# A change to a kernel

A Trainium2 kernel in raw Bass. Each change is traced through the code before it is run; then its result is given, and at the end why.

## The inputs

The reference program's inputs, by name, type and shape:

~~~text
x: float32 [6250, 256]
src: int32 [100000]
dst: int32 [100000]
L0_gnn_W1: float32 [256, 256]
L0_gnn_b1: float32 [256]
L0_gnn_W2: float32 [256, 256]
L0_gnn_b2: float32 [256]
L0_ffn_W_gat: float32 [256, 16]
L0_ffn_att_src: float32 [4, 4]
L0_ffn_att_dst: float32 [4, 4]
L0_ffn_b_gat: float32 [16]
L0_ffn_ln_gamma: float32 [16]
L0_ffn_ln_beta: float32 [16]
L0_ffn_W1: float32 [4, 256, 512]
L0_ffn_b1: float32 [4, 512]
L0_ffn_W2: float32 [4, 512, 256]
L0_ffn_b2: float32 [4, 256]
L0_ffn_edge_index: int32 [2, 131072]
~~~

## The kernel

This version passes the check below. Parts that the changes do not touch are left out, as marked.

~~~python
import concourse.bass as bass
from concourse import mybir
from contextlib import ExitStack
import itertools
F32, BF16, F16, I32 = mybir.dt.float32, mybir.dt.bfloat16, mybir.dt.float16, mybir.dt.int32
ALU = mybir.AluOpType
ACT = mybir.ActivationFunctionType
AX = mybir.AxisListType.X
RMAX = bass.bass_isa.ReduceOp.max
P = 128
N = 6250
D = 256
DC = D // P
NT = (N + P - 1) // P
# ... lines 15 to 21 left out
SETS = 4
# ... lines 23 to 25 left out
WIN = P
# ... lines 27 to 58 left out
def plan_layer1():
    build, apply, hist = {}, {}, {}
    step, chunk, done, closed = 0, 0, 0, {}
    free, current, queue = [0, 0], None, []
    for k in range(G1):
# ... lines 64 to 76 left out
        if current is None and queue and closed[queue[0]] < k:
            current, done = queue.pop(0), 0
# ... lines 79 to 94 left out
BUILD_IN, APPLY_IN, HIST_IN = plan_layer1()
# ... lines 96 to 101 left out
AGGC = N + WIN + (-(N + WIN)) % P
EF = 131072
FT = EF // P
HEADS, NE = 4, 4
# ... lines 106 to 108 left out
PIECES = 3
VAL = HE + HEADS
BT = 4
FG = FT // BT
ST = 2
TT = ST * BT
FSTEPS = FT // TT
STEPS = 76
FI = STEPS // SETS
FM = STEPS * ST
H0, H1 = 576, 800
# ... lines 120 to 127 stand in the diff
WORD = 0x40000000
EPS = 1e-5
# ... lines 130 to 132 left out
def program(nc, x, src, src_rest, dst, dst_rest, w1, b1, w2, b2, w_gat, att_src, att_dst, b_gat,
# ... lines 134 to 138 left out
    dest_tab = nc.dram_tensor("dest_tab", (AGGC, PIECES * 2 * HEADS), BF16).ap()
    yx_dram = nc.dram_tensor("yx_dram", (NT, P, (NE + 1) * D), F32).ap()
    held = []
    with ExitStack() as top:
# ... lines 143 to 173 left out
        node.update(e_self=sb("e_self", [P, NT, HEADS]), cnt=sb("same_cnt", [P, NT]),
                    top=node_part(4 * HEADS).rearrange("p (a b h) -> p a b h", a=2, b=2),
# ... lines 176 to 220 left out
        self.eng, self.sem, self.n = eng, sem, 0
# ... lines 222 to 243 left out
    def sem(name):
        held.append(nc.alloc_semaphore(name))
        return held[-1]
    return sem
class Sorter:
# ... lines 249 to 259 left out
    def vector_steps(self, dve):
# ... lines 261 to 267 left out
        def exchange(j):
            nonlocal count, cur
            lo, hi = halves(key[cur], j)
            to_lo, to_hi = halves(key[1 - cur], j)
            v.tensor_tensor(to_lo, lo, hi, ALU.min)
            v.tensor_tensor(to_hi, lo, hi, ALU.max).then_inc(self.stage_done, 1)
# ... lines 274 to 285 left out
        def change():
            nonlocal changes, cur, count
            dve.sem_inc(self.ready, 1)
# ... lines 289 to 297 left out
        for level in range(1, self.COL + 1):
# ... lines 299 to 303 left out
            elif level == self.COL - 1:
                lo, hi = halves(key[cur], level)
# ... lines 306 to 334 left out
    def before(self, n):
# ... lines 336 to 342 left out
def prologue(g, src, src_rest, dst, dst_rest):
    nc, x_sb, iota, ident = g["nc"], g["x_sb"], g["iota"], g["ident"]
    src_i, dst_left, nrel, row_i = g["src_i"], g["dst_left"], g["nrel"], g["row_i"]
    with ExitStack() as c:
        def sb(name, shape, dt=F32):
            return c.enter_context(nc.sbuf_tensor(name, shape, dt))
        sem = semaphores(nc, g["held"])
# ... lines 350 to 369 left out
        scale = sb("scale", [P, NT])
# ... lines 371 to 376 left out
        S = {n: sem("s_" + n) for n in names}
# ... lines 378 to 396 left out
        def _(pool):
# ... lines 398 to 416 left out
            first = dst_left[0:1, :]
# ... lines 418 to 535 left out
        def _(act):
            A = nc.scalar
# ... lines 538 to 563 left out
            for t in range(NT):
                if t % 3 == 2:
                    continue
                A.activation(x_sb[:, t, :], x_sb[:, t, :], ACT.Identity, bias=shift[:, t:t + 1],
                             scale=scale[:, t:t + 1]).then_inc(S["ta"], 1)
# ... lines 569 to 589 left out
        self.idx, self.gath, self.oh, self.summed, self.add, self.ch = (
            sem(f"left_{n}") for n in ("idx", "gath", "oh", "sum", "add", "ch"))
# ... lines 592 to 645 left out
def aggregate1(g):
    nc, agg, iota, row_i = g["nc"], g["agg"], g["iota"], g["row_i"]
    x_sb, a_buf, a_tab = g["x_sb"], g["a_buf"], g["a_tab"]
    with ExitStack() as c:
# ... lines 650 to 652 left out
        def sem(name):
            return sem_of(f"{name}_1")
# ... lines 655 to 671 left out
        cleared, applied, stored = sem("cleared"), sem("applied"), sem("stored")
# ... lines 673 to 694 left out
        def _(act):
            A = nc.scalar
# ... lines 697 to 797 left out
        def _(pe):
            t_ = nc.tensor
            for k in range(G1):
# ... lines 801 to 818 left out
                if k in APPLY_IN:
                    a, first, end = APPLY_IN[k]
# ... lines 821 to 839 left out
def transform(g):
# ... lines 841 to 845 left out
    with ExitStack() as c:
        sem = semaphores(nc, g["held"])
# ... lines 848 to 850 left out
        stored = sem("t_st")
# ... lines 852 to 871 left out
        def _(act):
            for t in range(NT):
                act.wait_ge(t_lin, t + 1)
                nc.scalar.activation(x_sb[:, t, :], lin[:, t % B, :], ACT.Relu,
                                     scale=g["rs_out"][:, t:t + 1]).then_inc(t_hid, 1)
# ... lines 877 to 889 left out
def aggregate2(g, node):
# ... lines 891 to 897 left out
    with ExitStack() as c:
# ... lines 899 to 901 left out
        def sem(name):
            return sem_of(f"{name}_2")
# ... lines 904 to 956 left out
        def _(act):
            A = nc.scalar
# ... lines 959 to 994 left out
        def _(dve):
# ... lines 996 to 1009 left out
            def unpack(step):
                word = sorter.result[:, :].bitcast(I32).rearrange("q (r p) -> q p r", p=P)
                spare = g["key"][0] if sorter.result is g["key"][1] else g["key"][1]
# ... lines 1013 to 1023 left out
                dve.sem_inc(hused, 2)
# ... lines 1025 to 1027 left out
                dve.sem_inc(s_row, 1)
# ... lines 1029 to 1038 left out
                dve.sem_inc(s_far, 1)
# ... lines 1040 to 1051 left out
            for k in range(G2 + 1):
                if k in apply_add_in:
# ... lines 1054 to 1056 left out
                    before = adds_before(k) - 1 - DC
                    for h in range(DC):
                        dve.wait_ge(added, before + h)
# ... lines 1060 to 1127 left out
def finish_nodes(g, node, node_tab, dest_tab, yx_dram, w_gat, att_src, att_dst, expert, expert_in):
# ... lines 1129 to 1135 left out
    with ExitStack() as c:
        def sb(name, shape, dt=F32):
            return c.enter_context(nc.sbuf_tensor(name, shape, dt))
        sem = semaphores(nc, g["held"])
# ... lines 1140 to 1149 left out
        real = sb("real", [P, 2])
        top = node["top"]
        z = sb("z_g", [P, NT, HEADS])
        spare = sb("spare_g", [P, PIECES * 2 * HEADS], BF16)
# ... lines 1154 to 1159 left out
        S = {n: sem("n_" + n) for n in
             ("w",
              "small",
              "ex",
              "mm",
# ... lines 1165 to 1172 left out
              "tr",
              "xt",
# ... lines 1175 to 1185 stand in the diff
            with nc.allow_non_contiguous_dma(reason="2048 biases, once"):
                sp.dma_start(expert["b1"][:, :], eb1.rearrange("e (c p) -> p (e c)", p=P)).then_inc(S["small"], 16)
            sp.dma_start(expert["b2"][:, :, :], eb2.partition_broadcast(P)).then_inc(S["small"], 16)
            for k in range(NB):
                t = (k + 1) * TB
                sp.wait_ge(S["x1"], t)
                sp.dma_start(yx_dram[k * TB:t, :, NE * D:(NE + 1) * D].rearrange("t p d -> p t d"),
# ... lines 1193 to 1199 stand in the diff
            sp.wait_ge(S["small"], 32)
            sp.wait_ge(S["x1st"], 16 * NB)
            sp.wait_ge(S["ex"], 16 * (NE + 1))
            sp.wait_ge(S["st"], 48)
        @b.gpsimd
        def _(pool):
            nc.gpsimd.memset(real[:, 0:1], 1.0).then_inc(S["real"], 1)
            pool.wait_ge(S["real"], 1)
# ... lines 1208 to 1216 stand in the diff
                                           top[:, 0, :, :].rearrange("p a h -> p (a h)"), P, RMAX).then_inc(S["all"], 1)
        @b.vector
# ... lines 1219 to 1225 stand in the diff
                step(v.tensor_copy(h[:, at, :], ps_h[k % 2][:, 0:TB * HE].rearrange("p (t v) -> p t v", t=TB)))
                dve.sem_inc(S["hc"], 1)
# ... lines 1228 to 1237 left out
            for k in range(NB):
                for t in range(k * TB, (k + 1) * TB + 2):
                    if t < (k + 1) * TB:
                        dve.wait_ge(S["mm"], t + 1)
# ... lines 1242 to 1254 left out
                dve.sem_inc(S["var"], 1)
# ... lines 1256 to 1260 left out
                dve.sem_inc(S["ab"], 1)
            features(NB - 2)
            features(NB - 1)
            dve.wait_ge(S["real"], 2)
# ... lines 1265 to 1271 left out
            dve.sem_inc(S["top"], 1)
            dve.wait_ge(S["all"], 1)
# ... lines 1274 to 1277 left out
            dve.sem_inc(S["tab"], 1)
# ... lines 1279 to 1281 left out
            dve.sem_inc(S["z"], 1)
# ... lines 1283 to 1287 left out
        def _(act):
            A = nc.scalar
            for k in range(NB + 1):
                if k >= 1:
                    for t in range((k - 1) * TB, k * TB):
                        act.wait_ge(S["tr"], t + 1)
                        A.activation(xt[:, :, t * P:(t + 1) * P],
                                     ps_t[t % 2][:, 0:D].rearrange("p (c n) -> p c n", c=DC), ACT.Copy).then_inc(S["xt"], 1)
                if k < NB:
                    at = slice(k * TB, (k + 1) * TB)
                    act.wait_ge(S["var"], k + 1)
                    A.activation(root[:, at], dev[:, at], ACT.Sqrt).then_inc(S["root"], 1)
                    act.wait_ge(S["ab"], k + 1)
                    for t in range(k * TB, (k + 1) * TB):
                        A.activation(xn[:, t % (2 * TB), :], x_sb[:, t, :], ACT.Identity, bias=shift[:, t:t + 1],
                                     scale=dev[:, t:t + 1]).then_inc(S["xn"], 1)
            act.wait_ge(S["z"], 1)
            A.activation(node["e_self"][:, :, :], z[:, :, :], ACT.Exp).then_inc(S["e"], 1)
        @b.tensor
        def _(pe):
            mm = nc.tensor.matmul
# ... lines 1309 to 1318 left out
            for k in range(NB + 1):
                if k < NB:
                    for t in range(k * TB, (k + 1) * TB):
# ... lines 1322 to 1326 left out
                        last.then_inc(S["mm"], 1)
# ... lines 1328 to 1341 left out
def own_guards(nc, held, node, ident, iota, tile_base, ed, node_tab, dest_tab):
    as_, ad, top = node["as_"], node["ad"], node["top"]
    with ExitStack() as c:
        def sb(name, shape, dt=F32):
            return c.enter_context(nc.sbuf_tensor(name, shape, dt))
        sem = semaphores(nc, held)
# ... lines 1348 to 1394 left out
        def _(act):
            def stage(k, L, n):
                act.wait_ge(L["max"], n + 1)
                nc.scalar.activation(idx[:, :], ed["src_i"][:, bass.ds(k * BT, BT)], ACT.Copy).then_inc(L["idx"], 1)
# ... lines 1399 to 1407 left out
        def _(dve):
# ... lines 1409 to 1430 left out
            with cond(dve):
# ... lines 1432 to 1434 left out
                dve.sem_inc(L["max"], 1)
                with dve.Fori(0, FG) as k:
                    terms(k, L)
                    v.tensor_copy(rel[:, :], ed["rel"][:, bass.ds(k * BT, BT)]).then_inc(L["rel"], 1)
                    w = dve.value_load(ed["win_i"][0:1, bass.ds(k, 1)], min_val=0, max_val=N)
                    maximum(k, L, k, w)
                with left(dve):
                    L = loops[1]
                    dve.sem_inc(L["max"], 1)
# ... lines 1444 to 1450 left out
                dve.sem_inc(g_fin, 1)
# ... lines 1452 to 1467 left out
                dve.sem_inc(g_z, 1)
# ... lines 1469 to 1499 left out
def gat_edges(nc, xt, node, ident, iota_bf, tile_base, ed, node_tab, dest_tab, yx_dram,
              b_gat, ln_gamma, ln_beta, expert, out):
    with ExitStack() as c:
# ... lines 1503 to 1506 left out
        def sem(name, ctx=c):
            return ctx.enter_context(nc.semaphore(name))
        sums = sb("sums", [PIECES * VAL, AGGC])
        y_keep = sb("y_keep", [P, KEEP, NE * D])
        hid = [sb(f"ehid{s}", [P, FC, P]) for s in range(2)]
        ps_h = [pb(f"ps_eh{s}") for s in range(2)]
        ps_y = [pb(f"ps_ey{s}") for s in range(2)]
# ... lines 1514 to 1519 stand in the diff
            win = [sb(f"ewin{s}", [P, ST, W], BF16, m) for s in range(SETS)]
# ... lines 1521 to 1528 left out
            y_sb = y_keep[:, KEEP - 1, :].rearrange("p (e d) -> p e d", e=NE)
# ... lines 1530 to 1532 left out
            S = {n: sem("e_" + n, m) for n in
                 ("id",
# ... lines 1535 to 1544 left out
                  "ev",
# ... lines 1546 to 1548 left out
                  "ymm",
                  "y",
                  "yst",
                  "yfree")}
            gath = [sem(f"e_gath{s}", m) for s in range(SETS)]
            winl = [sem(f"e_winl{s}", m) for s in range(SETS)]
            L = {n: sem("l_" + n, m) for n in
                 ("idx", "gath", "win", "oh", "t", "tcopy", "ad", "z", "e", "row", "val", "sum", "ev", "zc", "vc", "half")}
            b = m.enter_context(nc.Block())
# ... lines 1558 to 1571 stand in the diff
                        with sp.Fori(0, NT) as t:
                            sp.wait_ge(L["ev"], k * NT + t + 1)
                            for g in range(ST):
                                sp.dma_start(win[0][:, g, :], dest_tab[bass.ds(t * P, P), :]).then_inc(L["win"], 16)
            def gathers(s, done):
                for t in range(TT):
                    nc.gpsimd.indirect_dma_start(nrow[s][:, t, :], None, node_tab, bass.IndirectOffsetOnAxis(
                        ap=idx[s][:, t:t + 1], axis=0)).then_inc(done, 16)
            @b.gpsimd
            def _(pool):
                def body(i, steps):
                    for s in range(steps):
                        pool.wait_ge(S["idx"], i * SETS + s + 1)
                        pool.nop(nofuse=True)
                        gathers(s, gath[s])
# ... lines 1587 to 1595 left out
            def _(act):
                A = nc.scalar
                def stage(j, s, done):
                    A.activation(idx[s][:, :], ed["src_i"][:, bass.ds(j * TT, TT)], ACT.Copy).then_inc(done, 1)
                def windows(j, s):
                    for g in range(ST):
                        w = act.value_load(ed["win_i"][0:1, bass.ds(j * ST + g, 1)], min_val=0, max_val=N)
                        act.dma_start(win[s][:, g, :], dest_tab[bass.ds(w, WIN), :]).then_inc(winl[s], 16)
                def turned(j, s):
                    act.wait_ge(S["t"], j + 1)
                    act.wait_ge(S["ad"], j + SETS - 1)
                    A.activation(oh_t[s % 2][:, :, :].rearrange("p t e -> p (t e)"), ps_t[:, :],
                                 ACT.Copy).then_inc(S["tcopy"], 1)
                def weights(j, s):
                    act.wait_ge(S["z"], j + 2)
                    A.activation(val[s % 2][:, :, HE:VAL], z[s % 2][:, :, :], ACT.Exp).then_inc(S["e"], 1)
                def gelu(n, e):
                    act.wait_ge(S["h"], n + 1)
                    act.wait_ge(S["ymm"], n + 1)
                    for f in range(FC):
# ... lines 1616 to 1622 stand in the diff
                            act.wait_ge(S["row"], j + 1)
                            act.wait_ge(S["ad"], j + SETS)
# ... lines 1625 to 1631 stand in the diff
                            weights(j + 1, (s + 1) % SETS)
                for j in range(3):
                    stage(j, j, S["idx"])
                    windows(j, j)
# ... lines 1636 to 1644 stand in the diff
                        act.wait_ge(L["ev"], k * NT + 1)
                        stage(k, 0, L["idx"])
                        with act.Fori(0, NT) as t:
                            act.wait_ge(L["t"], k * NT + t + 1)
                            A.activation(oh_t[0][:, :, :].rearrange("p t e -> p (t e)"), ps_t[:, :],
                                         ACT.Copy).then_inc(L["tcopy"], 1)
                            act.wait_ge(L["z"], k * NT + t + 1)
                            A.activation(val[0][:, :, HE:VAL], z[0][:, :, :], ACT.Exp).then_inc(L["e"], 1)
            @b.vector
            def _(dve):
                v = nc.vector
                dve.sem_inc(S["y"], 2)
# ... lines 1657 to 1663 stand in the diff
                        last = v.tensor_scalar(oh[s][:, t, :], iota_bf[:, :], ed["rel"][:, bass.ds(j * TT + t, 1)], None,
                                               ALU.is_equal)
                    last.then_inc(S["oh"], 1)
                def exponents(s, chain, n, done):
# ... lines 1668 to 1678 left out
                    v.tensor_scalar(zz, zz, CAP, None, ALU.min).then_inc(done, 1)
                def weighted(s, chain, n, row, done):
# ... lines 1681 to 1693 left out
                    v.tensor_tensor(piece[h][:, :, 2, :], rest[:, :, :], piece[h][:, :, 1, :], ALU.subtract).then_inc(done, 1)
                row0 = {S["row"]: 2, L["row"]: 1}
                def evacuate(j, s):
                    dve.wait_ge(S["used"], j + SETS + 1)
                    for g in range(ST):
                        k = j * ST + g
                        dve.wait_ge(S["ev"], k + 2 * ST)
                        w = dve.value_load(ed["win_i"][0:1, bass.ds(k, 1)], min_val=0, max_val=N)
# ... lines 1702 to 1709 stand in the diff
                    else:
                        to = y_keep[:, bass.ds(tile - NOUT, 1), e * D:(e + 1) * D].rearrange("p a d -> p (a d)")
                    v.tensor_tensor(to, ps_y[e % 2][:, 0:D], b2[:, e, :], ALU.add).then_inc(S["y"], 1)
                def step_exponents(i, j, s):
# ... lines 1714 to 1720 stand in the diff
                        dve.wait_ge(S["used"], j + SETS - 1)
                        weighted(s, S["vch"], j, S["row"], S["val"])
                        if not last or s + 3 < SETS:
                            onehots(j + 3, (s + 3) % SETS)
                        if not first or s > 0:
# ... lines 1726 to 1750 stand in the diff
                    dve.sem_inc(L["ev"], 1)
                    with dve.Fori(0, FSTEPS) as k:
                        with dve.Fori(0, NT) as t:
                            n = k * NT + t
                            dve.wait_ge(L["ev"], n + 1)
                            v.tensor_scalar(left_rel[:, :], ed["left"][:, bass.ds(k * TT, TT)],
                                            tile_base[:, bass.ds(t, 1)], None, ALU.subtract).then_inc(L["oh"], 1)
# ... lines 1758 to 1773 left out
                            last.then_inc(L["ev"], 1)
            @b.tensor
            def _(pe):
                mm = nc.tensor.matmul
                pe.sem_inc(S["used"], SETS)
                pe.sem_inc(S["ad"], SETS)
                pe.sem_inc(S["tcopy"], 1)
                pe.sem_inc(S["hh"], 2)
                pe.sem_inc(S["ymm"], 2)
                def turn(s, done):
                    for t in range(TT):
                        last = nc.tensor.transpose(ps_t[:, t * P:(t + 1) * P], oh[s][:, t, :], ident_bf[:, :])
                    last.then_inc(done, 1)
                def destinations(s, half, done):
# ... lines 1788 to 1790 left out
                    last.then_inc(done, 1)
                def add_up(s, half, done):
# ... lines 1793 to 1797 left out
                    last.then_inc(done, 1)
# ... lines 1799 to 1802 left out
                def step_destinations(i, j, s):
                    pe.wait_ge(S["tcopy"], j + 2)
                    pe.wait_ge(winl[s], (i + 1) * (16 * ST))
                    pe.wait_ge(S["z"], j + 1)
                    destinations(s, s % 2, S["ad"])
                def step_sums(j, s):
                    pe.wait_ge(S["val"], j + 1)
                    pe.wait_ge(S["ev"], j * ST + ST)
                    add_up(s, s % 2, S["used"])
                def up(tile, n, e):
                    pe.wait_ge(S["hh"], n + 1)
                    for f in range(FC):
                        for h in range(DC):
                            last = mm(ps_h[e % 2][:, f * P:(f + 1) * P], w1[:, h, e, f * P:(f + 1) * P],
                                      xt[:, h, bass.ds(tile * P, P)], start=(h == 0), stop=(h == DC - 1), skip_group_check=True)
                    last.then_inc(S["h"], 1)
                def down(n, e):
                    pe.wait_ge(S["hh"], n + 3)
                    pe.wait_ge(S["y"], n + 1)
                    for f in range(FC):
# ... lines 1823 to 1850 stand in the diff
                        with pe.Fori(0, NT) as t:
                            n = k * NT + t
# ... lines 1853 to 1855 left out
                            pe.wait_ge(L["win"], (n + 1) * (16 * ST))
# ... lines 1857 to 1859 left out
        route(nc, c, sb, pb, sem, sums, xt, y_keep, hid, ps_h, ps_y, expert, ed["room"], node, ident, node_tab, yx_dram,
              b_gat, ln_gamma, ln_beta, out)
def route(nc, c, sb, pb, sem, sums, xt, y_keep, hid, ps_h, ps_y, expert, room, node, ident, node_tab, yx_dram,
          b_gat, ln_gamma, ln_beta, out):
# ... lines 1864 to 1869 stand in the diff
    w1, w2, b1, b2 = (expert[n] for n in ("w1", "w2", "b1", "b2"))
    S = sb("S", [P, NT, VAL])
# ... lines 1872 to 1878 left out
    gate = sb("r_gate", [P, NT, NE])
# ... lines 1880 to 1883 left out
    assert Q * TG == NOUT and TG * NX <= FA * P and FA <= NOUT + KEEP
    yx = [a.rearrange("p (a d) -> p a d", d=NX) for a in
          (xt_flat[:, 0:TG * NX], xt_flat[:, AGGC:AGGC + TG * NX], room[:, 0:TG * NX])]
    CUT = 9
    x_at = [a.rearrange("p (a d) -> p a d", d=D) for a in
            (xt_flat[:, TG * NX:TG * NX + CUT * D], xt_flat[:, AGGC + TG * NX:AGGC + TG * NX + CUT * D],
             room[:, TG * NX:TG * NX + (KEEP + NDIR - 2 * CUT) * D])]
    assert TG * NX + CUT * D <= FA * P and CUT <= KEEP <= 2 * CUT
# ... lines 1892 to 1897 left out
    r_par, r_ch, r_tr, r_red, r_act, r_actd = (sem(f"r_{n}") for n in ("parl", "ch", "tr", "red", "act", "actd"))
    r_in = [sem(f"r_in{s}") for s in range(F)]
# ... lines 1900 to 1913 stand in the diff
            done[0] += 1
            dve.wait_ge(r_ymm, n + 1)
            if n < UK:
                v.tensor_tensor(y_keep[:, tile - NOUT, e * D:(e + 1) * D], ps_y[n % 2][:, 0:D], b2[:, e, :],
                                ALU.add).then_inc(r_y, 1)
                return
            if n > UK:
                dve.wait_ge(r_dir, n - UK)
            v.tensor_tensor(part[n % 2][:, :], ps_y[n % 2][:, 0:D], b2[:, e, :], ALU.add).then_inc(r_y, 1)
            dve.wait_ge(r_y, n + 1)
            x = x_late(tile - NOUT)
# ... lines 1925 to 1931 stand in the diff
            four = lambda a: a.rearrange("p t (h e) -> p t h e", h=HEADS)
# ... lines 1933 to 2014 left out
            step(v.tensor_tensor(gate[:, :, :], gate[:, :, :], cnt[:, :, :], ALU.mult))
            step(v.tensor_reduce(mean[:, :, 0], gate[:, :, :], AX, ALU.add))
            step(v.reciprocal(mean[:, :, 1], mean[:, :, 0]))
            step(v.tensor_tensor(gate[:, :, :], gate[:, :, :], mean[:, :, 1].unsqueeze(2).to_broadcast([P, NT, NE]), ALU.mult))
# ... lines 2019 to 2046 stand in the diff
    def _(sp):
        for n, a in enumerate((b_gat, ln_gamma, ln_beta)):
            sp.dma_start(par[:, n, :], a.partition_broadcast(P)).then_inc(r_par, 16)
        sp.dma_start(same_row[:, :], node_tab[N - 1, :].partition_broadcast(P)).then_inc(r_par, 16)
        def load(q):
            sp.dma_start(yx[q % F], yx_dram[q * TG:(q + 1) * TG, :, :].rearrange("a p d -> p a d")).then_inc(r_in[q % F], 16)
        for q in range(F):
            load(q)
# ... lines 2055 to 2079 stand in the diff
            for e in range(2):
                pool.wait_ge(r_kadd, k * 3 + e + 1)
                nc.gpsimd.tensor_tensor(x_late(k), x_late(k), y[:, e * D:(e + 1) * D], ALU.add).then_inc(r_kadd, 1)
            if k + 1 in (CUT, KEEP):
                first = 0 if k + 1 == CUT else CUT
# ... lines 2085 to 2090 stand in the diff
        A = nc.scalar
        def gelu(n):
            e = n % NE
            act.wait_ge(r_h, n + 1)
            if n >= 2:
                act.wait_ge(r_ymm, n - 1)
            for f in range(FC):
                last = A.activation(hid[n % 2][:, f, :], ps_h[n % 2][:, f * P:(f + 1) * P], ACT.Gelu,
                                    bias=b1[:, e * FC + f:e * FC + f + 1])
            last.then_inc(r_hh, 1)
        def weigh_kept(k):
            if NOUT + k >= FA:
                act.wait_ge(r_y, (NOUT + k - FA + 1) * NE)
# ... lines 2104 to 2109 stand in the diff
                A.activation(same[:, :, :], same[:, :, :], ACT.Exp).then_inc(r_actd, 1)
            elif i == 2:
# ... lines 2112 to 2129 stand in the diff
        def up(n):
            tile, e = FA + n // NE, n % NE
            if n >= 2:
                pe.wait_ge(r_hh, n - 1)
            for f in range(FC):
                for h in range(DC):
                    last = mm(ps_h[n % 2][:, f * P:(f + 1) * P], w1[:, h, e, f * P:(f + 1) * P],
                              xt[:, h, tile * P:(tile + 1) * P], start=(h == 0), stop=(h == DC - 1), skip_group_check=True)
            last.then_inc(r_h, 1)
        def down(n):
            pe.wait_ge(r_hh, n + 1)
            if n >= 2:
                pe.wait_ge(r_y, n - 1)
            for f in range(FC):
                last = mm(ps_y[n % 2][:, 0:D], hid[n % 2][:, f, :], w2[:, n % NE, f, :], start=(f == 0),
                          stop=(f == FC - 1), skip_group_check=True)
            last.then_inc(r_ymm, 1)
# ... lines 2147 to 2170 left out
    cut = EFULL * P
# ... lines 2172 to 2195 left out
~~~

## The check

Each version is built for the chip and then run in the instruction-level simulator with its race detector on. The run must end, and the outputs must be finite and agree with the reference within bounds. A version can fail by a data race, a semaphore race, a deadlock, NaN or inf, wrong values, a read of memory that it has not written, or a refusal by the build. The simulator fills memory that was never written with NaN and refuses most reads of bytes that still belong to an earlier tile. The race detector takes semaphore waits and drains, with what follows from them, as order. Queue order serves between TensorE's matmuls and transposes, except in the row-tile case below; on another engine it does not order a compute instruction's write after an earlier compute instruction's read, whatever the distance. It also counts as data races, when nothing orders them, two engines on one PSUM bank and 32-partition quadrant, reads included; two matmuls from different row tiles of one tiling mode into one bank and quadrant; and two Pool instructions in which different Q7 cores both read or both write the same 16 partitions, the cores being counted from each operand's start partition. A wait on an engine's compute instruction covers its earlier compute instructions. Most reads of SBUF or PSUM bytes last written under another tensor's name are refused, padding included.

## Change 1, to the kernel above

~~~diff
--- before.py
+++ after.py
@@ -120,8 +120,10 @@
 NHE = (H1 - H0) // HC
 assert FI * SETS == STEPS and NHE * HC == H1 - H0
 EP = 2
-FA = STEPS * EP // NE
-NOUT, KEEP = 28, 13
+LOOPED = STEPS * EP // NE
+EXTRA = (0, 9)
+FA = LOOPED + len(EXTRA)
+NOUT, KEEP = 30, 13
 NDIR = NT - NOUT - KEEP
 BITS = 13
 SAME = 1 << BITS
@@ -1175,11 +1177,13 @@
               "h",
               "hc",
               "row",
-              "top", "all", "z", "e", "tab", "st", "real")}
+              "top", "all", "z", "e", "tab", "st", "real", "pad")}
         b = c.enter_context(nc.Block())
         @b.sync
         def _(sp):
             ew1, eb1, ew2, eb2 = expert_in
+            sp.wait_ge(S["pad"], 1)
+            sp.dma_start(dest_tab[NT * P:AGGC, :], spare[:, :]).then_inc(S["st"], 16)
             sp.dma_start(wg[:, :, :], w_gat.rearrange("(c p) n -> p c n", p=P)).then_inc(S["w"], 16)
             sp.dma_start(att[:, 0, :], att_src.rearrange("h e -> (h e)").partition_broadcast(P)).then_inc(S["w"], 16)
             sp.dma_start(att[:, 1, :], att_dst.rearrange("h e -> (h e)").partition_broadcast(P)).then_inc(S["w"], 16)
@@ -1193,7 +1197,6 @@
                              x_sb[:, k * TB:t, :]).then_inc(S["x1st"], 16)
             sp.wait_ge(S["row"], 2 * NB)
             sp.dma_start(node_tab.rearrange("(t p) v -> p t v", p=P), row[:, :, :]).then_inc(S["st"], 16)
-            sp.dma_start(dest_tab[NT * P:AGGC, :], spare[:, :]).then_inc(S["st"], 16)
             sp.wait_ge(S["tab"], 1)
             sp.dma_start(dest_tab[0:NT * P, :].rearrange("(t p) v -> p t v", p=P),
                          dest[:, :, :, :].rearrange("p t c h -> p t (c h)")).then_inc(S["st"], 16)
@@ -1208,9 +1211,9 @@
             nc.gpsimd.affine_select(out=real[:, 0:1], in_=real[:, 0:1], compare_op=ALU.is_ge, fill=0.0,
                                     base=NREST - 1, pattern=[[0, 1]], channel_multiplier=-1).then_inc(S["real"], 1)
             ew1, _, ew2, _ = expert_in
-            pool.wait_ge(S["mm"], NT)
             for e in range(NE):
                 pool.dma_start(expert["w1"][:, :, e, :], ew1[e, :, :].rearrange("(c p) f -> p c f", p=P)).then_inc(S["ex"], 16)
+            pool.wait_ge(S["mm"], NT)
             pool.dma_start(expert["w2"][:, :, :, :], ew2.rearrange("e (c p) d -> p e c d", p=P)).then_inc(S["ex"], 16)
             pool.wait_ge(S["top"], 1)
             nc.gpsimd.partition_all_reduce(top[:, 1, :, :].rearrange("p a h -> p (a h)"),
@@ -1219,7 +1222,7 @@
         def _(dve):
             v = nc.vector
             step = Chain(dve, S["ch"])
-            v.memset(spare[:, :], 0.0)
+            v.memset(spare[:, :], 0.0).then_inc(S["pad"], 1)
             def features(k):
                 at = slice(k * TB, (k + 1) * TB)
                 dve.wait_ge(S["h"], k + 1)
@@ -1514,6 +1517,7 @@
         w1, w2, b1, b2 = (expert[n] for n in ("w1", "w2", "b1", "b2"))
         with ExitStack() as m:
             W = PIECES * 2 * HEADS
+            PER_LOOP = SETS * EP // NE
             ident_bf = sb("ident_bf", [P, P], BF16, m)
             idx = [sb(f"eidx{s}", [P, TT], I32, m) for s in range(SETS)]
             nrow = [sb(f"nrow{s}", [P, TT, VAL], F32, m) for s in range(SETS)]
@@ -1558,14 +1562,15 @@
             @b.sync
             def _(sp):
                 sp.sem_inc(S["yfree"], NE)
-                with sp.Fori(0, NOUT) as i:
-                    for e in range(NE):
-                        n = i * NE + e
-                        sp.wait_ge(S["y"], n + 3)
-                        sp.dma_start(yx_dram[bass.ds(i, 1), :, e * D:(e + 1) * D].rearrange("a p d -> (a p) d"),
-                                     y_sb[:, e, :]).then_inc(S["yst"], 16)
-                        sp.wait_ge(S["yst"], (n + 1) * 16)
-                        sp.sem_inc(S["yfree"], 1)
+                for lo, hi, before in ((0, EXTRA[1] * PER_LOOP, NE), (EXTRA[1] * PER_LOOP, NOUT, 2 * NE)):
+                    with sp.Fori(lo, hi) as i:
+                        for e in range(NE):
+                            n = i * NE + e
+                            sp.wait_ge(S["y"], n + before + 3)
+                            sp.dma_start(yx_dram[bass.ds(i, 1), :, e * D:(e + 1) * D].rearrange("a p d -> (a p) d"),
+                                         y_sb[:, e, :]).then_inc(S["yst"], 16)
+                            sp.wait_ge(S["yst"], (n + 1) * 16)
+                            sp.sem_inc(S["yfree"], 1)
                 left = sp.value_load(ed["left_i"][0:1, 0:1], min_val=0, max_val=1)
                 with sp.If(left > 0):
                     with sp.Fori(0, FSTEPS) as k:
@@ -1616,7 +1621,10 @@
                         last = A.activation(hid[e % 2][:, f, :], ps_h[e % 2][:, f * P:(f + 1) * P], ACT.Gelu,
                                             bias=b1[:, e * FC + f:e * FC + f + 1])
                     last.then_inc(S["hh"], 1)
-                def body(i, last=False):
+                def extra(x):
+                    for e in range(NE):
+                        gelu(EXTRA[x] * SETS * EP + x * NE + e, e)
+                def body(i, before, last=False):
                     for s in range(SETS):
                         j = i * SETS + s
                         if not last or s + 3 < SETS:
@@ -1625,7 +1633,7 @@
                             stage(j + 3, (s + 3) % SETS, S["idx"])
                             windows(j + 3, (s + 3) % SETS)
                         for p in range(EP):
-                            gelu(j * EP + p, (s * EP + p) % NE)
+                            gelu(j * EP + p + before, (s * EP + p) % NE)
                         if not last or s + 2 < SETS:
                             turned(j + 2, (s + 2) % SETS)
                         if not last or s + 1 < SETS:
@@ -1636,9 +1644,13 @@
                 turned(0, 0)
                 turned(1, 1)
                 weights(0, 0)
-                with act.Fori(0, FI - 1) as i:
-                    body(i)
-                body(FI - 1, last=True)
+                extra(0)
+                with act.Fori(0, EXTRA[1]) as i:
+                    body(i, NE)
+                extra(1)
+                with act.Fori(EXTRA[1], FI - 1) as i:
+                    body(i, 2 * NE)
+                body(FI - 1, 2 * NE, last=True)
                 left = act.value_load(ed["left_i"][0:1, 0:1], min_val=0, max_val=1)
                 with act.If(left > 0):
                     with act.Fori(0, FSTEPS) as k:
@@ -1657,7 +1669,6 @@
                 dve.sem_inc(S["row"], 1)
                 dve.sem_inc(S["z"], 1)
                 v.tensor_copy(ident_bf[:, :], ident[:, :]).then_inc(S["id"], 1)
-                v.memset(sums[:, :], 0.0).then_inc(S["ev"], 2 * ST)
                 def onehots(j, s):
                     dve.wait_ge(S["used"], j + 1)
                     for t in range(TT):
@@ -1702,8 +1713,8 @@
                         to = sums[:, bass.ds(w, WIN)]
                         v.tensor_tensor(to, to, ps_sum[s % 2][0:PIECES * VAL, g * WIN:(g + 1) * WIN],
                                         ALU.add).then_inc(S["ev"], 1)
-                def output(n, e, tile=None):
-                    dve.wait_ge(S["ymm"], n + 3)
+                def output(n, e, before, tile=None):
+                    dve.wait_ge(S["ymm"], n + before + 3)
                     if tile is None:
                         dve.wait_ge(S["yfree"], n + 1)
                         to = y_sb[:, e, :]
@@ -1714,7 +1725,14 @@
                     dve.wait_ge(gath[s], (i + 1) * (16 * TT))
                     dve.wait_ge(S["ad"], j + SETS + 1)
                     exponents(s, S["zch"], j, S["z"])
-                def body(i, first=False, last=False, keep=False):
+                def extra(x):
+                    n = EXTRA[x] * SETS * EP
+                    if x:
+                        for p in range(EP):
+                            output(n - EP + p, NE - EP + p, x * NE)
+                    for e in range(NE):
+                        output(n + e, e, x * NE, LOOPED + x)
+                def body(i, before, first=False, last=False, keep=False, fresh=False):
                     for s in range(SETS):
                         j = i * SETS + s
                         dve.wait_ge(S["e"], j + 1)
@@ -1726,25 +1744,31 @@
                             evacuate(j - 1, (s - 1) % SETS)
                         if not last or s + 1 < SETS:
                             step_exponents(i if s + 1 < SETS else i + 1, j + 1, (s + 1) % SETS)
-                        if not first or s > 0:
-                            tile = i * (SETS * EP // NE) + (s - 1) * EP // NE
+                        if not first and not fresh or s > 0:
+                            tile = i * PER_LOOP + (s - 1) * EP // NE
                             for p in range(EP):
-                                output((j - 1) * EP + p, ((s - 1) * EP + p) % NE,
+                                output((j - 1) * EP + p, ((s - 1) * EP + p) % NE, before,
                                        tile if keep and s > 0 or keep == 2 else None)
                 for j in range(3):
                     onehots(j, j)
+                v.memset(sums[:, :], 0.0).then_inc(S["ev"], 2 * ST)
                 step_exponents(0, 0, 0)
-                body(0, first=True)
-                KI = NOUT // (SETS * EP // NE)
-                with dve.Fori(1, KI) as i:
-                    body(i)
-                body(KI, keep=1)
+                extra(0)
+                body(0, NE, first=True)
+                KI = NOUT // PER_LOOP
+                with dve.Fori(1, EXTRA[1]) as i:
+                    body(i, NE)
+                extra(1)
+                body(EXTRA[1], 2 * NE, fresh=True)
+                with dve.Fori(EXTRA[1] + 1, KI) as i:
+                    body(i, 2 * NE)
+                body(KI, 2 * NE, keep=1)
                 with dve.Fori(KI + 1, FI - 1) as i:
-                    body(i, keep=2)
-                body(FI - 1, last=True, keep=2)
+                    body(i, 2 * NE, keep=2)
+                body(FI - 1, 2 * NE, last=True, keep=2)
                 evacuate(STEPS - 1, SETS - 1)
                 for p in range(EP):
-                    output((STEPS - 1) * EP + p, ((SETS - 1) * EP + p) % NE, FA - 1)
+                    output((STEPS - 1) * EP + p, ((SETS - 1) * EP + p) % NE, 2 * NE, LOOPED - 1)
                 left = dve.value_load(ed["left_i"][0:1, 0:1], min_val=0, max_val=1)
                 with dve.If(left > 0):
                     dve.wait_ge(S["ev"], FM + 2 * ST)
@@ -1823,28 +1847,37 @@
                         last = mm(ps_y[e % 2][:, 0:D], hid[e % 2][:, f, :], w2[:, e, f, :], start=(f == 0),
                                   stop=(f == FC - 1), skip_group_check=True)
                     last.then_inc(S["ymm"], 1)
-                def body(i, first=False, last=False):
+                def extra(x):
+                    n = EXTRA[x] * SETS * EP + x * NE
+                    for e in range(NE):
+                        up(LOOPED + x, n + e, e)
+                        if x or e >= EP:
+                            down(n + e - EP, (e - EP) % NE)
+                def body(i, before, last=False):
                     for s in range(SETS):
                         j = i * SETS + s
                         for p in range(EP):
-                            up(i * (SETS * EP // NE) + s * EP // NE, j * EP + p, (s * EP + p) % NE)
-                            if not first or s > 0:
-                                down((j - 1) * EP + p, ((s - 1) * EP + p) % NE)
+                            n = j * EP + p + before
+                            up(i * PER_LOOP + s * EP // NE, n, (s * EP + p) % NE)
+                            down(n - EP, ((s - 1) * EP + p) % NE)
                         if not last or s + 2 < SETS:
                             step_turn(j + 2, (s + 2) % SETS)
                         if not last or s + 1 < SETS:
                             step_destinations(i if s + 1 < SETS else i + 1, j + 1, (s + 1) % SETS)
                         step_sums(j, s)
+                extra(0)
                 pe.wait_ge(S["id"], 1)
                 step_turn(0, 0)
                 step_turn(1, 1)
                 step_destinations(0, 0, 0)
-                body(0, first=True)
-                with pe.Fori(1, FI - 1) as i:
-                    body(i)
-                body(FI - 1, last=True)
+                with pe.Fori(0, EXTRA[1]) as i:
+                    body(i, NE)
+                extra(1)
+                with pe.Fori(EXTRA[1], FI - 1) as i:
+                    body(i, 2 * NE)
+                body(FI - 1, 2 * NE, last=True)
                 for p in range(EP):
-                    down((STEPS - 1) * EP + p, ((SETS - 1) * EP + p) % NE)
+                    down((STEPS - 1) * EP + p + 2 * NE, ((SETS - 1) * EP + p) % NE)
                 left = pe.value_load(ed["left_i"][0:1, 0:1], min_val=0, max_val=1)
                 with pe.If(left > 0):
                     with pe.Fori(0, FSTEPS) as k:
@@ -1864,6 +1897,7 @@
     TG = 2
     F = 3
     Q = NOUT // TG
+    assert Q % F == 0
     NX = (NE + 1) * D
     U = (NT - FA) * NE
     UK = (NOUT + KEEP - FA) * NE
@@ -1900,14 +1934,21 @@
     r_out = [sem(f"r_out{s}") for s in range(F)]
     r_add, r_dir, r_dout = sem("r_add"), sem("r_dir"), sem("r_dout")
     r_xk, r_kmul, r_kadd, r_kout = sem("r_xk"), sem("r_kmul"), sem("r_kadd"), sem("r_kout")
+    r_pmul, r_padd = sem("r_pmul"), sem("r_padd")
     r_h, r_hh, r_ymm, r_y = sem("r_h"), sem("r_hh"), sem("r_ymm"), sem("r_y")
     asked = {}
+    stored = [(0, n) for n in range(Q // F * TG)]
+    kept = [(1, k) for k in range(KEEP)]
+    POOLED = []
+    while stored or kept:
+        POOLED += stored[:TG] + kept[:TG]
+        stored, kept = stored[TG:], kept[TG:]
     b = c.enter_context(nc.Block())
     @b.vector
     def _(dve):
         v = nc.vector
         step = Chain(dve, r_ch)
-        done = [0]
+        done, spent = [0], [-8.0]
         def output():
             n = done[0]
             tile, e = FA + n // NE, n % NE
@@ -1925,7 +1966,7 @@
             v.scalar_tensor_tensor(x, part[n % 2][:, :], gate[:, tile, e:e + 1], x, ALU.mult, ALU.add).then_inc(r_dir, 1)
         def ask():
             dve.sem_inc(r_act, 1)
-            asked[len(asked) + 1] = done[0]
+            asked[len(asked) + 1] = done[0] + (1 if spent[0] > 1.7 else 0)
         def gates():
             e_self, h, ad = node["e_self"], node["h"], node["ad"]
             bc = lambda a: a.unsqueeze(3).to_broadcast([P, NT, HEADS, NE])
@@ -2019,28 +2060,27 @@
             ask()
             yield 1.5
         def combine():
-            for q in range(Q):
+            for n, q in enumerate(q for q in range(Q) if q % F != F - 1):
                 dve.wait_ge(r_in[q % F], (q // F + 1) * 16)
                 for e in range(NE):
                     for a in range(TG):
                         if e > 0:
-                            dve.wait_ge(r_add, q * (NE * TG) + (e - 1) * TG + a + 1)
+                            dve.wait_ge(r_add, n * (NE * TG) + (e - 1) * TG + a + 1)
                         x = yx[q % F][:, a, NE * D:NX]
                         v.scalar_tensor_tensor(x, yx[q % F][:, a, e * D:(e + 1) * D], gate[:, q * TG + a, e:e + 1], x,
                                                ALU.mult, ALU.add).then_inc(r_add, 1)
                         yield 0.55
-        spent = -8.0
         for cost in gates():
-            spent += cost
-            if spent >= 3.4 and done[0] < UK:
+            spent[0] += cost
+            if spent[0] >= 3.1 and done[0] < UK:
                 output()
-                spent = 0.0
+                spent[0] = 0.0
         dve.wait_ge(r_xk, 48)
         for cost in combine():
-            spent += cost
-            if spent >= 2.9 and done[0] < U:
+            spent[0] += cost
+            if spent[0] >= 2.4 and done[0] < U:
                 output()
-                spent = 0.0
+                spent[0] = 0.0
         while done[0] < U:
             output()
     @b.sync
@@ -2055,25 +2095,26 @@
         for i, x in enumerate(x_at):
             lo, hi = NOUT + i * CUT, min(NOUT + (i + 1) * CUT, NT)
             sp.dma_start(x, yx_dram[lo:hi, :, NE * D:NX].rearrange("a p d -> p a d")).then_inc(r_xk, 16)
-        for q in range(Q):
-            sp.wait_ge(r_add, (q + 1) * (NE * TG))
+        mine = [q for q in range(Q) if q % F != F - 1]
+        for n, q in enumerate(mine):
+            sp.wait_ge(r_add, (n + 1) * (NE * TG))
             sp.dma_start(out[q * (TG * P):(q + 1) * (TG * P), :].rearrange("(a p) d -> p a d", p=P),
                          yx[q % F][:, :, NE * D:NX]).then_inc(r_out[q % F], 16)
-            if q >= 1 and q - 1 + F < Q:
-                sp.wait_ge(r_out[(q - 1) % F], ((q - 1) // F + 1) * 16)
-                load(q - 1 + F)
+            if n >= 1 and n + 1 < len(mine):
+                was = mine[n - 1]
+                sp.wait_ge(r_out[was % F], (was // F + 1) * 16)
+                load(mine[n + 1])
         for i in range(NDIR):
             sp.wait_ge(r_dir, (i + 1) * NE)
             t = NOUT + KEEP + i
             rows = min(N - t * P, P)
             sp.dma_start(out[t * P:t * P + rows, :], x_late(KEEP + i)[0:rows, :]).then_inc(r_dout, 16)
-        for s in range(F):
-            sp.wait_ge(r_out[s], len(range(s, Q, F)) * 16)
+        for s in range(F - 1):
+            sp.wait_ge(r_out[s], Q // F * 16)
         sp.wait_ge(r_dout, 16 * NDIR)
     @b.gpsimd
     def _(pool):
-        pool.wait_ge(r_xk, 48)
-        for k in range(KEEP):
+        def add_kept(k):
             y = y_keep[:, k, :]
             pool.wait_ge(r_kmul, (k + 1) * NE)
             nc.gpsimd.tensor_tensor(y[:, 0:2 * D], y[:, 0:2 * D], y[:, 2 * D:4 * D], ALU.add).then_inc(r_kadd, 1)
@@ -2085,6 +2126,29 @@
                 pool.wait_ge(r_kadd, (k + 1) * 3)
                 pool.dma_start(out[(NOUT + first) * P:(NOUT + k + 1) * P, :].rearrange("(a p) d -> p a d", p=P),
                                x_at[first // CUT][:, 0:k + 1 - first, :]).then_inc(r_kout, 16)
+        def add_stored(n):
+            i, a = divmod(n, TG)
+            q, y = i * F + F - 1, yx[F - 1][:, a, :]
+            x = y[:, NE * D:NX]
+            pool.wait_ge(r_pmul, (n + 1) * NE)
+            nc.gpsimd.tensor_tensor(y[:, 0:2 * D], y[:, 0:2 * D], y[:, 2 * D:4 * D], ALU.add).then_inc(r_padd, 1)
+            for e in range(2):
+                pool.wait_ge(r_padd, n * 3 + e + 1)
+                nc.gpsimd.tensor_tensor(x, x, y[:, e * D:(e + 1) * D], ALU.add).then_inc(r_padd, 1)
+            if a == TG - 1:
+                pool.wait_ge(r_padd, (n + 1) * 3)
+                pool.dma_start(out[q * (TG * P):(q + 1) * (TG * P), :].rearrange("(a p) d -> p a d", p=P),
+                               yx[F - 1][:, :, NE * D:NX]).then_inc(r_out[F - 1], 16)
+                pool.wait_ge(r_out[F - 1], (i + 1) * 16)
+                if q + F < Q:
+                    pool.dma_start(yx[F - 1], yx_dram[(q + F) * TG:(q + F + 1) * TG, :, :]
+                                   .rearrange("a p d -> p a d")).then_inc(r_in[F - 1], 16)
+        pool.wait_ge(r_xk, 48)
+        for kind, n in POOLED:
+            if kind:
+                add_kept(n)
+            else:
+                add_stored(n)
         pool.wait_ge(r_kout, 32)
     @b.scalar
     def _(act):
@@ -2104,6 +2168,14 @@
             for e in range(NE):
                 y = y_keep[:, k, e * D:(e + 1) * D]
                 A.activation(y, y, ACT.Copy, scale=gate[:, NOUT + k, e:e + 1]).then_inc(r_kmul, 1)
+        def weigh_stored(n):
+            i, a = divmod(n, TG)
+            if a == 0:
+                act.wait_ge(r_in[F - 1], (i + 1) * 16)
+            for e in range(NE):
+                y = yx[F - 1][:, a, e * D:(e + 1) * D]
+                t = (i * F + F - 1) * TG + a
+                A.activation(y, y, ACT.Copy, scale=gate[:, t, e:e + 1]).then_inc(r_pmul, 1)
         def answer(i):
             act.wait_ge(r_act, i)
             if i == 1:
@@ -2112,18 +2184,25 @@
                 A.activation(mean[:, :, 2], mean[:, :, 1], ACT.Sqrt).then_inc(r_actd, 1)
             elif i == 3:
                 A.activation(gate[:, :, :], sc[:, :, :], ACT.Exp).then_inc(r_actd, 1)
-        kept = None
+        todo = None
         for n in range(U):
             gelu(n)
             for i, before in asked.items():
                 if before + 1 == n:
                     answer(i)
                     if i == 4:
-                        kept = 0
-            if kept is not None and kept < KEEP:
-                weigh_kept(kept)
-                kept += 1
-        assert kept == KEEP
+                        todo = list(POOLED)
+            if todo:
+                kind, k = todo.pop(0)
+                if kind:
+                    weigh_kept(k)
+                else:
+                    weigh_stored(k)
+        for kind, k in todo:
+            if kind:
+                weigh_kept(k)
+            else:
+                weigh_stored(k)
     @b.tensor
     def _(pe):
         mm = nc.tensor.matmul
~~~

### Trace

1. Hunks in order.
 - Constants: LOOPED = 76·2/4 = 38, EXTRA = (0, 9), FA = 40, NOUT = 30, NDIR = 49−30−13 = 6.
 - finish_nodes: semaphore "pad"; the dest_tab padding store from `spare` moves to the front of SP; the w1 loads move above the Pool wait on "mm"; the DVE memset increments "pad".
 - gat_edges setup and SP: PER_LOOP = 2; the y stores are split into tiles 0..17 and 18..29.
 - ACT: `extra`, and gelu indices gain `before`.
 - DVE: the `sums` memset moves after the one-hots; `output` gains `before`; there is `extra`, a `fresh` body and new loop bounds.
 - PE: `extra(0)` goes in front of the first turns; indices gain `before`.
 - route: sets with q % 3 == 2 are weighed on ACT and added on Pool (r_pmul, r_padd, yx[2], r_in[2], r_out[2]); the pacing numbers change.

2. Shapes. Q = 15, Q·TG = 30, Q % F = 0. TG·NX = 2·1280 = 2560; plus 9·256 gives 4864, at most FA·P = 5120. FA = 40 is at most 43. `room` now needs 2560 + 1·256 columns, where it needed 2560 + 3·256. The asserts hold, and nothing grows.

3. Padding store. Who writes `spare` before SP reads it? `v.memset(spare[:, :], 0.0).then_inc(S["pad"], 1)` does, and SP has `sp.wait_ge(S["pad"], 1)`. The final wait for "st" at 48 still counts three stores. This one is closed.

4. w1 loads. They no longer wait for the "mm" matmuls. Whether the expert w1 bytes overlap anything that those matmuls read is decided by left-out allocation lines, so it stays open.

5. Numbering of the down/up stream. Extra tile 38 takes indices 0..3, loop n below 72 takes n+4, extra tile 39 takes 76..79, and later n takes n+8.
 - DVE `output` waits for ymm at index+3. With two initial increments, that is exactly the matmul of that index.
 - SP waits for y at n+4+3, then n+8+3, which is the same rule.
 - PE ends with index 150+p+8 = 158, 159, so 160 in total.
 - DVE extra(1) first does n = 70, 71 with e = 2, 3, then tile 39. The `fresh` body skips s = 0, so nothing is done twice.
 - Kept tiles: body(15, keep=1) starts at tile 30, the last is 37, and the extras go to y_keep[8] and [9]. Route continues at tile 40, y_keep[10]. The counts agree.

6. Does the start of the pipeline still run, with the extras at different places on PE and ACT? PE issues, before any turn: `extra(0)`, then `pe.wait_ge(S["id"], 1)`, `step_turn(0, 0)`, `step_turn(1, 1)`, `step_destinations(0, 0, 0)`. ACT issues: three stages and windows, `turned(0, 0)`, `turned(1, 1)`, `weights(0, 0)`, then `extra(0)`.

7. PE by hand. `pe.sem_inc(S["hh"], 2)` gives hh = 2.
 - e = 0: up(38, 0, 0) waits hh ≥ 1 and runs; h = 1. `if x or e >= EP` is false.
 - e = 1: up(38, 1, 1) waits hh ≥ 2 and runs; h = 2.
 - e = 2: up(38, 2, 2) executes `pe.wait_ge(S["hh"], n + 1)`, that is hh ≥ 3. Only gelu(0) can supply the third increment, through `last.then_inc(S["hh"], 1)` on ACT.

8. ACT by hand. `turned(0, 0)` begins with `act.wait_ge(S["t"], 1)`. The increment of "t" is the `done` of `turn`, reached through `step_turn`, which PE issues only after extra(0). The few lines of step_turn are left out, but its place in PE's stream is printed.
 Could an initial increment of "t" open it? The initial increments printed for PE are used, ad, tcopy, hh and ymm; for DVE y, row and z; for SP yfree. None is for "t", and a wait of j+1 for turn j leaves no room for one.
 Even past that point, `weights(0, 0)` waits for z ≥ 2. DVE starts z at 1 and adds the next increment in step_exponents, after `dve.wait_ge(S["ad"], j + SETS + 1)` = 5. PE gives ad 4 at the start, and the fifth comes only from destinations(0), again after extra(0).

9. Can another engine free the circle? DVE passes its one-hots (used = 4 covers j = 0..2) and the memset, then stops at the gather or ad wait. SP waits for y ≥ 7. Pool only gathers. No printed line outside gelu increments hh after the start. So PE waits for ACT's gelu(0), and ACT waits for PE's first transpose, both behind in-order streams. The Trainium skill (TensorE: Matmul & The Clock Gate) lets TensorE pull only weight loads ahead, with matmuls kept in program order. A transpose is a matmul there, so it cannot pass the blocked up(2). The cycle holds on every schedule.

10. Moved `sums` memset: add_up of step 0 waits `S["ev"]` ≥ 2, and evacuate waits for k+4. The memset still supplies 4 before either is needed, and no printed access to sums comes earlier in the block.

11. Route, briefly. DVE takes 10 sets with counter n, and SP's wait of (n+1)·8 matches it. For SP's reload at n ≥ 1, `was` = mine[n−1] and the next set is mine[n+1], which has the same q % F: 0→3, 1→4. Pool's reload of yx[2] comes after `pool.wait_ge(r_out[F - 1], (i + 1) * 16)`, and ACT waits for r_in[2] at (i+1)·16 before weighing. POOLED has 10 + 13 entries in the same order on both engines. No fault appears here, and this part lies behind the stall anyway.

12. Weighing. The certain fault is the circle at start-up of gat_edges: hh ≥ 3 on PE against t ≥ 1 on ACT. The only open matter ahead of it is the earlier w1 load, which could be a data race if its bytes were shared, and the printed lines do not show that. The forecast is that the run stops with PE and ACT waiting for each other.

Verdict before the run: it deadlocks (chance of passing: 3 in 100).

### Result

The version deadlocked.

~~~text
DeadlockException: Deadlock detected!
simulate(): machine quiescent with 46 timeline(s) still parked — deadlock:
  core 0 I-24661: parked on SemWait { wait: SyncWait { sync_type: semaphore, id: 101, ant_name: Some("e_idx"), wait_mode: sem_ge_reg, wait_value: None, wait_reg: Some("Pool_tmp_24658") }, receive_overhead_ns: 8 }
  core 0 I-24825: parked on SemWait { wait: SyncWait { sync_type: semaphore, id: 103, ant_name: Some("e_t"), wait_mode: sem_ge_imm, wait_value: Some(1), wait_reg: None }, receive_overhead_ns: 4 }
  core 0 I-25709: parked on SemWait { wait: SyncWait { sync_type: semaphore, id: 105, ant_name: Some("e_ad"), wait_mode: sem_ge_imm, wait_value: Some(5), wait_reg: None }, receive_overhead_ns: 7 }
[cut]
~~~

## Trying a fix

Steps 6 to 9 found this circle. The message shows ACT at `e_t` ≥ 1 and DVE at `e_ad` ≥ 5; Pool's `e_idx` value is in a register, and PE's line is cut. ACT must run `extra(0)` before `turned(0, 0)`, which keeps PE's early extra tile.

~~~diff
--- before.py
+++ after.py
@@ -1642,8 +1642,8 @@
                     stage(j, j, S["idx"])
                     windows(j, j)
+                extra(0)
                 turned(0, 0)
                 turned(1, 1)
                 weights(0, 0)
-                extra(0)
                 with act.Fori(0, EXTRA[1]) as i:
                     body(i, NE)
~~~

gelu(0) and gelu(1) pass on the starting ymm of 2 and release up(2) and up(3); down(0) and down(1) raise ymm to 4 for gelu(2) and gelu(3), needing only y's starting 2. PE then reaches its turns. No count or space changes. At extra(1) both engines have finished the same steps. The open risks are the earlier w1 load's bytes and route, never reached so far; a pass is likelier than not. Chance of passing: 77 in 100.

The patched version stopped with an error in the simulator.

~~~text
RuntimeError: Attempt to update semaphore #152 r_in2 in software dma but it must start at 0 and instead its value is 16
~~~

### A second try, on top of the first

The first fault is gone: the run reached route, where a second one that it hid shows. The message says that semaphore 152, `r_in2`, held 16 when a software DMA came to update it, and that such a semaphore must start at 0. `for q in range(F):` makes SP load set 2 through its hardware queue, which gives `r_in[2]` its 16. `add_stored(1)` has a == TG - 1 and q + F = 5 < 15, so Pool issues its first DMA on `r_in[F - 1]`, a software one. The change's new reload in `add_stored` set this off; the trace's step 11 checked only counts. All loads into `yx[2]` must come from Pool, the first included. `r_out[2]` and `r_kout` are raised by Pool alone, and `r_in[0]`, `r_in[1]` by SP alone.

~~~diff
--- before.py
+++ after.py
@@ -2091,5 +2091,5 @@
         def load(q):
             sp.dma_start(yx[q % F], yx_dram[q * TG:(q + 1) * TG, :, :].rearrange("a p d -> p a d")).then_inc(r_in[q % F], 16)
-        for q in range(F):
+        for q in range(F - 1):
             load(q)
         for i, x in enumerate(x_at):
@@ -2144,4 +2144,6 @@
                     pool.dma_start(yx[F - 1], yx_dram[(q + F) * TG:(q + F + 1) * TG, :, :]
                                    .rearrange("a p d -> p a d")).then_inc(r_in[F - 1], 16)
+        pool.dma_start(yx[F - 1], yx_dram[(F - 1) * TG:F * TG, :, :]
+                       .rearrange("a p d -> p a d")).then_inc(r_in[F - 1], 16)
         pool.wait_ge(r_xk, 48)
         for kind, n in POOLED:
~~~

`r_in[2]` is now at 0 at its first software DMA, and five Pool loads bring it to 80, the last count ACT waits for. Pool issues its first load at the block's start, where SP did, so the bytes should be as free. Later loads still follow ACT's wait through `r_pmul` and `r_out[2]`. ACT and Pool take POOLED in one order, so no circle appears. The remaining risk is a further fault in the rest of route or in left-out lines. Chance of passing: 83 in 100.

The patched version passed the check.

The passing run confirms both edits together as a cure. They give up ACT's first turns ahead of its extra gelus, and SP's issue of the set 2 load. Neither patch was the sole way: PE's `extra(0)` after `step_destinations(0, 0, 0)`, or a second semaphore, should serve. "needing only y's starting 2" omits `pe.wait_ge(S["hh"], n + 3)`; step 11 checked order too, not "only counts". The patched version was not run on a chip.

## Why change 1 failed

The rule that decides the first fault is that each engine takes its semaphore waits in the order of its stream. The skill page on TensorE adds that matmuls stay in program order. Before the change both PE and ACT passed the first turns before any up or gelu, so the handshakes met in one order. A chip would hang too (not run).

The second rule comes from the simulator's message: a semaphore that a software DMA increments must start at 0. The Trainium skill (DMA: Bandwidth & Descriptors) likewise asks for a dedicated semaphore that is 0 at its first DMA use. Before the change SP issued every load on `r_in`, so no software DMA touched those semaphores.

The trace in hindsight. The forecast of a deadlock was right, and by the real cause. Steps 7 and 8 decided it, and step 9 closed the other ways out.

Step 8 rested partly on the left-out body of `step_turn` and on no hidden initial increment of "t"; ACT parked at `e_t` ≥ 1 shows that no initial increment opened that wait. PE's own line is cut and the body stays unprinted, but the first try, which moved only ACT's `extra(0)`, got past this point.

Step 4 left the early w1 load open. The patched version keeps that load, so the simulator has no objection; this says nothing of a chip.

Step 11 found no fault in route, yet one was there. Its order of waits and its counts stood, but it did not ask which engine issues each DMA on `r_in[F - 1]`. The first try's run was refused there, because SP made the first load and Pool the reload.

To carry over. When a block of work is inserted into the start-up of several engine streams, write out each stream's order of waits. Where the block stands on different sides of another handshake in two streams, check that the waits close no circle, counting how many trips the initial semaphore increments allow. The passing version still has DVE's `extra(0)` after `step_exponents(0, 0, 0)` while PE's stands before its first turn, so the same side everywhere is not required. When a DMA moves to another engine, list every DMA on its semaphore with its issuer, the first load included, and check that the semaphore is still at 0 when the first software DMA raises it.
